# A change to a kernel

A Trainium2 kernel in raw Bass. Each change is traced through the code before it is run; then its result is given, and at the end why.

## The inputs

The reference program's inputs, by name, type and shape:

~~~text
x: float32 [8, 64, 512]
ctx_1024: float32 [8, 1601, 512]
mask_BxS2_bk0: bool [8, 1601]
L0_xattn_kv_gate: float32 []
L0_xattn_gamma_media: float32 [512]
L0_xattn_beta_media: float32 [512]
L0_xattn_gamma_lat: float32 [512]
L0_xattn_beta_lat: float32 [512]
L0_xattn_Wq: float32 [512, 512]
L0_xattn_Wk: float32 [512, 512]
L0_xattn_Wv: float32 [512, 512]
L0_xattn_Wout: float32 [512, 512]
L0_ffn_shared_w1: float32 [2048, 512]
L0_ffn_shared_w2: float32 [512, 2048]
L0_ffn_experts_w1: float32 [8, 2048, 512]
L0_ffn_experts_w2: float32 [8, 512, 2048]
L0_ffn_gate_w: float32 [8, 512]
~~~

## The kernel

This version passes the check below. Parts that the changes do not touch are left out, as marked.

~~~python
from contextlib import ExitStack
import concourse.bass as bass
from concourse import mybir
F32 = mybir.dt.float32
# ... lines 5 to 10 stand in the diff
P = 128
EPS = 1e-5
WEIGHT_SCALE = 256.0
UNSCALE = 1.0 / WEIGHT_SCALE
MASKED = -1e30
LOWEST = -3.0e38
def perceiver_kernel(nc, x, ctx_in, mask, kv_gate, gamma_media, beta_media, gamma_media_cols, gamma_lat, beta_lat,
                     wq, wk_t, wv, wout, w1, w2, gate_w_t, kv_latents, out):
    B, NQ, D = x.shape
    F = ctx_in.shape[1]
    HEADS = 8
    DH = D // HEADS
    DT = D // P
    TOK = B * NQ
    TT = TOK // P
    HQ_TILES = HEADS * NQ // P
# ... lines 27 to 34 left out
    CH = 416
    LAST = KEYS - (CHUNKS - 1) * CH
    LAST_MEDIA = LAST - NQ
    assert LAST <= 512 and FULL == 12 and DT == 4 and HQ_TILES == 4 and TT == 4
    es = ExitStack()
    first_half = ExitStack()
    with es:
        def keep(name, shape, dt):
            return es.enter_context(nc.sbuf_tensor(name, shape, dt))
        def sb(name, shape, dt):
            return first_half.enter_context(nc.sbuf_tensor(name, shape, dt))
        def sem(name):
            return es.enter_context(nc.semaphore(name))
        xres = keep("residual", [P, TT, D], F32)
        oT = [keep("heads_t_hi", [P, HQ_TILES, TOK], F16), keep("heads_t_lo", [P, HQ_TILES, TOK], F16)]
        ident = keep("ident", [P, P], F32)
# ... lines 51 to 54 left out
        pT = [[sb(f"probs_t{i}_{h}", [P, KT, P], F16) for h in ("hi", "lo")] for i in range(2)]
# ... lines 56 to 94 left out
        s_id, s_half, s_zero = sem("ident_ready"), sem("minus_half_ready"), sem("q_blockdiag_zeroed")
# ... lines 96 to 99 left out
        s_whi, s_wlo = sem("weights_hi"), sem("weights_lo")
# ... lines 101 to 127 left out
        def cells(t, last, tiles=range(KT)):
# ... lines 129 to 131 left out
        block = first_half.enter_context(nc.Block())
        @block.sync
        def _(sp):
            sp.dma_start(xres[:], x.rearrange("b n d -> (b n) d").rearrange("(t p) d -> p t d", p=P)).then_inc(s_xin, 16)
            sp.dma_start(wq_f, wq.rearrange("(t p) n -> p t n", p=P)).then_inc(s_wq, 16)
            sp.dma_start(wk_f, wk_t.rearrange("(t p) n -> p t n", p=P)).then_inc(s_wk, 16)
            sp.dma_start(wv_f, wv.rearrange("(t p) n -> p t n", p=P)).then_inc(s_wv, 16)
            sp.wait_ge(s_lat, 2 * TT)
            sp.dma_start(kv_latents.rearrange("(t p) d -> p t d", p=P), kvl).then_inc(s_kvst, 16)
            sp.wait_ge(s_kvst, 16)
            def load_batch(b, first):
                if first:
                    sp.wait_ge(s_whi, 3)
                    sp.wait_ge(s_wlo, 3)
                    sp.wait_ge(s_bk, 1)
                else:
                    sp.wait_ge(s_nh, KT * b)
                    sp.wait_ge(s_nl, KT * b)
                    sp.wait_ge(s_mf, b)
                bs = bass.ds(b, 1) if not isinstance(b, int) else slice(b, b + 1)
                sp.dma_start(xs[:, 0:FULL, :], ctx_in[bs, 0:FULL * P, :].rearrange("o (t p) d -> p (o t) d", p=P)).then_inc(s_ctx, 16)
                sp.dma_start(xs[0:REM, FULL, :], ctx_in[bs, FULL * P:F, :].rearrange("o p d -> (o p) d")).then_inc(s_ctx, 16)
                sp.dma_start(xs[0:NQ, LAT, :], kv_latents.rearrange("(b n) d -> b n d", n=NQ)[bs, :, :].rearrange("o p d -> (o p) d")).then_inc(s_ctx, 16)
                sp.dma_start(mask_u8[:, :], mask[bs, :].broadcast_to((P, F))).then_inc(s_mk, 16)
            load_batch(0, True)
            with sp.Fori(1, B) as b:
                load_batch(b, False)
        @block.gpsimd
        def _(pool):
            pool.dma_start(gl_bc, gamma_lat.broadcast_to((P, D))).then_inc(s_aff, 16)
            pool.dma_start(bl_bc, beta_lat.broadcast_to((P, D))).then_inc(s_aff, 16)
            pool.dma_start(gm_bc[:], gamma_media.broadcast_to((P, D))).then_inc(s_aff, 16)
            pool.dma_start(bm_bc[:], beta_media.broadcast_to((P, D))).then_inc(s_aff, 16)
            pool.dma_start(gm_col[:], gamma_media_cols).then_inc(s_aff, 16)
            pool.dma_start(gate_c[:], kv_gate.broadcast_to((P, 1))).then_inc(s_aff, 16)
            pool.memset(ident[:], 0.0).then_inc(s_id, 1)
            pool.memset(masked[:], MASKED).then_inc(s_half, 1)
            pool.memset(half[:], -0.5).then_inc(s_half, 1)
            pool.wait_ge(s_id, 1)
            pool.affine_select(out=ident[:], in_=ident[:], compare_op=ALU.not_equal, fill=1.0, base=0,
                               pattern=[[-1, P]], channel_multiplier=1).then_inc(s_id, 1)
            pool.wait_ge(s_half, 2)
            for n in range(2):
                pool.wait_ge(s_st, 3 * (n + 1))
                pool.tensor_tensor(rstd[:, 0:TT], mv[:, 0:TT, 1], half[:, 0:TT], ALU.pow).then_inc(s_rs, 1)
            def media_rstd(n):
                pool.wait_ge(s_ve, n)
                pool.tensor_tensor(rstd[:], mv[:, :, 1], half[:], ALU.pow).then_inc(s_rd, 1)
            def mask_bias(b1):
                pool.wait_ge(s_mk, b1 * 16)
                pool.tensor_tensor(pool_spare[:], masked[:], masked[:], ALU.add)
                pool.tensor_copy(mask_f[:], mask_u8[:]).then_inc(s_mc, 1)
                pool.wait_ge(s_mc, b1)
                pool.tensor_tensor(mask_f[:], mask_f[:], masked[:, 0:1].broadcast_to((P, F)), ALU.mult).then_inc(s_mf, 1)
            media_rstd(1)
            mask_bias(1)
            with pool.Fori(1, B) as b:
                media_rstd(b + 1)
                pool.wait_ge(s_sfree, CHUNKS * HQ_TILES * b)
                mask_bias(b + 1)
        @block.scalar
        def _(act):
# ... lines 194 to 196 left out
            split_hi(wqs[0], wq_f, WEIGHT_SCALE).then_inc(s_whi, 1)
            act.wait_ge(s_wk, 16)
            split_hi(wk[0][:], wk_f, WEIGHT_SCALE).then_inc(s_whi, 1)
            act.wait_ge(s_wv, 16)
            split_hi(wvs[0][:], wv_f, WEIGHT_SCALE).then_inc(s_whi, 1)
# ... lines 202 to 204 left out
            act.wait_ge(s_zero, 1)
# ... lines 206 to 212 left out
            def take(kind, b):
# ... lines 214 to 222 left out
                if kind[0] == "P":
                    dst = pT[kind[1] % 2][0]
                    if kind[2] < 3:
                        split_hi(dst[:, 4 * kind[2]:4 * kind[2] + 4, :], p[:].rearrange("p (k q) -> p k q", q=P)).then_inc(done, 1)
                    else:
                        split_hi(dst[0:REM, FULL, :], p[0:REM, 0:P])
                        split_hi(dst[0:NQ, LAT, :], p[0:NQ, P:2 * P]).then_inc(done, 1)
                elif kind[0] == "x":
                    i = kind[1]
                    if i < 12:
                        act.activation(xT[0][:, i % 4, (i // 4) * 512:(i // 4) * 512 + 512], p[:], ACT.Copy,
                                       scale=gm_col[:, i % 4:i % 4 + 1]).then_inc(done, 1)
                    elif i == 12:
                        for dt in range(DT):
                            last = act.activation(xT[0][:, dt, FULL * P:F], p[:, dt * REM:(dt + 1) * REM], ACT.Copy,
                                                  scale=gm_col[:, dt:dt + 1])
# ... lines 239 to 296 left out
        def _(dve):
# ... lines 298 to 377 left out
            def take(kind, b):
# ... lines 379 to 387 left out
                if kind[0] == "P":
                    hi, lo = pT[kind[1] % 2]
# ... lines 390 to 418 left out
            def chunk_max(t, c, b):
# ... lines 420 to 422 left out
                lo = c * CH
# ... lines 424 to 439 left out
            def attended(t, b):
# ... lines 441 to 452 left out
                dve.scalar_tensor_tensor(usb[:, 0, :], pul[:], unorm[:, 1:2], usb[:, 1, :], ALU.mult, ALU.add).then_inc(s_u, 1)
            def row_low(tiles, b):
                for k in tiles:
                    n = NQ if k == LAT else P
                    dve.wait_ge(s_nh, KT * b + k + 1)
                    dve.tensor_tensor(xn[1][0:n, k, :], xs[0:n, k, :], xn[0][0:n, k, :], ALU.subtract).then_inc(s_nl, 1)
            def normalise(tiles, n):
                dve.wait_ge(s_rd, n)
                for k in tiles:
                    dve.tensor_scalar(xs[:, k, :], xs[:, k, :], mv[:, k, 0:1], rstd[:, k:k + 1],
                                      ALU.subtract, ALU.mult).then_inc(s_norm, 1)
# ... lines 464 to 468 left out
            def batch(b, first, last):
                if not first:
                    attended(3, b - 1)
                dve.tensor_copy(qb_now[:], qb_all[:, bass.ds(b * HQ_TILES, HQ_TILES)]).then_inc(s_qbn, 1)
# ... lines 473 to 528 left out
        def _(pe):
            def product(out_, lhs, rhs, first, last):
                pe.matmul(out_, lhs[0], rhs[0], start=first, stop=False)
                pe.matmul(out_, lhs[0], rhs[1], start=False, stop=False)
                return pe.matmul(out_, lhs[1], rhs[0], start=False, stop=last)
# ... lines 534 to 539 left out
            pe.wait_ge(s_wlo, 1)
# ... lines 541 to 631 left out
            pe.wait_ge(s_wlo, 3)
# ... lines 633 to 666 left out
                attend_all(3)
            p_rounds = [[], [], [], []]
            batch(0, True, False)
            with pe.Fori(1, B - 1) as b:
                batch(b, False, False)
            batch(B - 1, False, True)
# ... lines 673 to 687 stand in the diff
    DT = D // P
    TOK = TT * P
    NQ = P // 2
# ... lines 691 to 754 stand in the diff
            for k, w in enumerate((w1, w2)):
                if not first:
                    sp.wait_ge(s_wh[k], NJ * s + j - 1)
                    sp.wait_ge(s_wlo[k], NJ * s + j - 1)
                sp.dma_start(wst[k][j % 2][:], w[sets, j].rearrange("o p t h -> p (o t) h")).then_inc(s_wl[k][j % 2], 16)
        for j in range(NJ):
            load(0, j, j < 2)
        with sp.Fori(1, NSETS) as s:
# ... lines 763 to 788 stand in the diff
            for b in range(2):
# ... lines 790 to 830 stand in the diff
        def layernorm(src, dst, ready, n, done):
            for i in range(TT):
                dve.wait_ge(ready, i + 1)
                last = dve.bn_stats(stats[:, i, :], src[:, i, :])
            last.then_inc(s_st, 1)
            dve.wait_ge(s_st, 3 * n + 1)
            for i in range(TT):
                last = dve.bn_aggr(mv[:, i, :], stats[:, i, :])
# ... lines 839 to 849 stand in the diff
                r = slice(NQ * b, NQ * b + NQ)
                last = dve.tensor_reduce(smax[r, i:i + 1], pb[i][r, r], AX.X, ALU.max, negate=True)
            last.then_inc(s_mx, 1)
        for i in range(TT):
            dve.wait_ge(s_ex, i + 1)
            dve.reciprocal(srec[:, i:i + 1], ssum[:, i:i + 1]).then_inc(s_rc, 1)
        for i in range(TT):
            dve.wait_ge(s_rc, i + 1)
# ... lines 858 to 874 stand in the diff
            dve.max_index(topi[:, i, :], top[:, i, :], logits[:, i, :]).then_inc(s_g3, 1)
# ... lines 876 to 926 stand in the diff
            pe.matmul(out_, lhs[0], rhs[0], start=first, stop=False)
            pe.matmul(out_, lhs[0], rhs[1], start=False, stop=False)
            return pe.matmul(out_, lhs[1], rhs[0], start=False, stop=last)
        pe.wait_ge(s_wol, 1)
        for i in range(TT):
            for t in range(DT):
                last = product(pb[i][:], [o[:, t, i * P:(i + 1) * P] for o in oT], [w[:, t, :] for w in wo], t == 0, t == DT - 1)
            last.then_inc(s_y, 1)
        for i in range(TT):
            pe.wait_ge(s_n2, i + 1)
            for dt in range(DT):
                last = pe.transpose(pb[4 + i][:, dt * P:(dt + 1) * P], x2n[:, i, dt * P:(dt + 1) * P], ident[:])
            last.then_inc(s_t2, 1)
        for i in range(TT):
            pe.wait_ge(s_c2, i + 1)
            pe.wait_ge(s_x1, i + 1)
            for dt in range(DT):
                last = pe.matmul(pb[i][:, 0:P], x2T[:, i, dt, :], x2T[:, i, dt, :], start=dt == 0, stop=dt == DT - 1)
            last.then_inc(s_ss, 1)
        for i in range(TT):
            pe.wait_ge(s_pn, i + 1)
            pe.matmul(pb[4 + i][:], pbd[:, i, :], x2n[:, i, :], start=True, stop=True).then_inc(s_so, 1)
        for i in range(TT):
            pe.wait_ge(s_n3, i + 1)
            for dt in range(DT):
                last = pe.transpose(pb[i][:, dt * P:(dt + 1) * P], x3n[:, i, dt * P:(dt + 1) * P], ident[:])
            last.then_inc(s_t3, 1)
        pe.wait_ge(s_wol, 2)
# ... lines 955 to 990 stand in the diff
    import numpy as np
    import concourse.bacc as bacc
    from concourse.bass_utils import run_bass_kernel_spmd
    nc = bacc.Bacc("TRN2", target_bir_lowering=False, num_devices=1)
    arrays = {}
# ... lines 996 to 998 left out
    D = x.shape[2]
    DT = D // P
    HC = 512
    w1 = np.concatenate([np.asarray(L0_ffn_shared_w1)[None], np.asarray(L0_ffn_experts_w1)])
    w2 = np.concatenate([np.asarray(L0_ffn_shared_w2)[None], np.asarray(L0_ffn_experts_w2)])
    sets, hidden, _ = w1.shape
    w1 = w1.reshape(sets, hidden // HC, HC, DT, P).transpose(0, 1, 4, 3, 2)
    w2 = w2.reshape(sets, D, hidden // HC, HC // P, P).transpose(0, 2, 4, 3, 1)
# ... lines 1007 to 1009 left out
    perceiver_kernel(
# ... lines 1011 to 1015 left out
        gamma_media=given("gamma_media", gamma_media.reshape(1, D)),
        beta_media=given("beta_media", np.asarray(L0_xattn_beta_media).reshape(1, D)),
        gamma_media_cols=given("gamma_media_cols", gamma_media.reshape(DT, P).T),
        gamma_lat=given("gamma_lat", np.asarray(L0_xattn_gamma_lat).reshape(1, D)),
# ... lines 1020 to 1023 left out
        wout=given("wout", np.asarray(L0_xattn_Wout)),
        w1=given("w1", w1),
# ... lines 1026 to 1032 left out
~~~

## The check

Each version is built for the chip and then run in the instruction-level simulator with its race detector on. The run must end, and the outputs must be finite and agree with the reference within bounds. A version can fail by a data race, a semaphore race, a deadlock, NaN or inf, wrong values, a read of memory that it has not written, or a refusal by the build. The simulator fills memory that was never written with NaN and refuses most reads of bytes that still belong to an earlier tile. The race detector takes semaphore waits and drains, with what follows from them, as order. Queue order serves between TensorE's matmuls and transposes, except in the row-tile case below; on another engine it does not order a compute instruction's write after an earlier compute instruction's read, whatever the distance. It also counts as data races, when nothing orders them, two engines on one PSUM bank and 32-partition quadrant, reads included; two matmuls from different row tiles of one tiling mode into one bank and quadrant; and two Pool instructions in which different Q7 cores both read or both write the same 16 partitions, the cores being counted from each operand's start partition. A wait on an engine's compute instruction covers its earlier compute instructions. Most reads of SBUF or PSUM bytes last written under another tensor's name are refused, padding included.

## Change 1, to the kernel above

~~~diff
--- before.py
+++ after.py
@@ -5,6 +5,7 @@
 F16 = mybir.dt.float16
 U8 = mybir.dt.uint8
 U32 = mybir.dt.uint32
+I32 = mybir.dt.int32
 ALU = mybir.AluOpType
 ACT = mybir.ActivationFunctionType
 AX = mybir.AxisListType
@@ -673,15 +674,6 @@
             give(("U", 3), B - 1)
             give(("V", 3), B - 1)
         first_half.close()
-        if w1 is None:
-            blk2 = es.enter_context(nc.Block())
-            s_dump = sem("dump")
-            @blk2.sync
-            def _(sp):
-                for h in range(2):
-                    sp.dma_start(out[h], oT[h][:]).then_inc(s_dump, 16)
-                sp.wait_ge(s_dump, 32)
-            return
         second_half(nc, es, xres, oT, ident, wout, w1, w2, gate_w_t, out)
 def second_half(nc, es, xres, oT, ident, wout, w1, w2, gate_w_t, out):
     TT, D = xres.shape[1], xres.shape[2]
@@ -691,64 +683,130 @@
     NSETS, NJ, _, _, HC = w1.shape
     HT = HC // P
     E = gate_w_t.shape[2]
+    assert NSETS == E + 1 and E % 2 == 0 and TOK % P == 0
     def sb(name, shape, dt):
         return es.enter_context(nc.sbuf_tensor(name, shape, dt))
     def sem(name):
         return es.enter_context(nc.semaphore(name))
-    wo_f = sb("wout_f32", [P, DT, D], F32)
-    wo = [sb("wout_hi", [P, DT, D], F16), sb("wout_lo", [P, DT, D], F16)]
+    CHUNK = 4 * HC
+    PARITY = NJ * 2 * 2 * CHUNK
+    wbuf = sb("weights_split", [P, 2 * PARITY], F16)
+    def split_weights(parity, j, k):
+        at = [(((parity * NJ + j) * 2 + k) * 2 + h) * CHUNK for h in range(2)]
+        return [wbuf[:, a:a + CHUNK].rearrange("p (t c) -> p t c", t=4) for a in at]
+    place = [PARITY]
+    def early(words, dt, parts):
+        n = words * (2 if dt == F32 else 1)
+        a = wbuf[:, place[0]:place[0] + n]
+        place[0] += n
+        return (a.bitcast(F32) if dt == F32 else a).rearrange("p (t c) -> p t c", t=parts)
+    wo_f = early(DT * D, F32, DT)
+    wo = [early(DT * D, F16, DT) for _ in range(2)]
+    x1 = early(TT * D, F32, TT)
+    x2n = early(TT * D, F32, TT)
+    x2T = early(TT * D, F32, TT).rearrange("p t (d q) -> p t d q", d=DT)
+    x3n = early(TT * D, F32, TT)
+    pbd = early(TT * P, F32, TT)
+    assert place[0] <= 2 * PARITY
+    place[0] = PARITY // 2
+    x3T = [early(DT * TOK, F16, DT) for _ in range(2)]
+    hT = [[early(HT * TOK, F16, HT) for _ in range(2)] for _ in range(2)]
+    hf = early(2 * TOK, F32, 2)
+    assert place[0] <= PARITY
+    x2 = xres
+    x3r = oT
     gw_f = sb("gate_w_f32", [P, DT, E], F32)
     gw = [sb("gate_w_hi", [P, DT, E], F16), sb("gate_w_lo", [P, DT, E], F16)]
-    x1 = sb("x_after_media", [P, TT, D], F32)
-    x2n = sb("x_self_norm", [P, TT, D], F32)
-    x2T = sb("x_self_norm_t", [P, TT, DT, P], F32)
-    acc = sb("x_after_self", [P, TT, D], F32)
-    x3n = sb("x_ffn_norm", [P, TT, D], F32)
-    x3T = [sb("x_ffn_t_hi", [P, DT, TOK], F16), sb("x_ffn_t_lo", [P, DT, TOK], F16)]
     stats = sb("stats2", [P, TT, 6], F32)
     mv = sb("mean_var2", [P, TT, 2], F32)
     rstd = sb("rstd2", [P, TT], F32)
     half = sb("minus_half2", [P, TT], F32)
-    pbd = sb("self_probs", [P, TT, P], F32)
     smax = sb("self_max", [P, TT], F32)
     ssum = sb("self_sum", [P, TT], F32)
     srec = sb("self_rec", [P, TT], F32)
-    iota8 = sb("iota8", [P, E], F32)
+    iota = sb("iota", [P, TOK], F32)
+    ident16 = sb("ident_f16", [P, P], F16)
+    before_f = sb("before_f32", [P, P], F32)
+    before = sb("before", [P, P], F16)
+    ones = sb("ones", [P, P], F16)
     logits = sb("gate_logits", [P, TT, E], F32)
     top = sb("top_values", [P, TT, 8], F32)
     topi = sb("top_index", [P, TT, 8], U32)
     topf = sb("top_index_f", [P, TT, 2], F32)
     gate = sb("gate_step", [P, TT, 4], F32)
-    gates = sb("gates", [P, TT, NSETS], F32)
-    g1hot = sb("gate_second", [P, TT, E], F32)
+    hot = [sb("first_choice", [P, TT, E], F32), sb("second_choice", [P, TT, E], F32)]
+    chosen = sb("chosen", [P, TT, E], F32)
+    chosen16 = sb("chosen_f16", [P, TT, E], F16)
+    gates = sb("gates", [P, TT, E], F32)
+    first_gate = sb("first_gate", [P, TT, E], F32)
+    gsplit = sb("gates_split", [P, TT, E, 2], F16)
+    slot = sb("slot", [P, TT, E], F32)
+    rank1 = sb("rank_step", [P, TT, E], F32)
+    PAD = 4
+    run = sb("block_sums", [1, 4, PAD + E], F32)
+    table = sb("counts", [1, E + E + 1], I32)
     wst = [[sb(f"w{k + 1}_f32_{i}", [P, 4, HC], F32) for i in range(2)] for k in range(2)]
-    wsp = [[[sb(f"w{k + 1}_{h}_{i}", [P, 4, HC], F16) for h in ("hi", "lo")] for i in range(2)] for k in range(2)]
-    hf = sb("hidden_f32", [P, 2, TOK], F32)
-    hT = [[sb(f"hidden_{h}_{i}", [P, HT, TOK], F16) for h in ("hi", "lo")] for i in range(2)]
+    sel = sb("selection", [P, TT, P], F16)
+    selT = sb("selection_t", [P, TOK], F16)
+    gnow = sb("gates_now", [P, TT, 2], F16)
+    gslot = sb("slot_gate", [P, 1], F32)
+    xb = [sb("block_x_hi", [P, DT, P], F16), sb("block_x_lo", [P, DT, P], F16)]
+    bf = sb("block_hidden_f32", [P, 2, HC], F32)
+    bT = [sb("block_hidden_hi", [P, NJ, HC], F16), sb("block_hidden_lo", [P, NJ, HC], F16)]
+    yb = [sb("block_y_hi", [P, D], F16), sb("block_y_lo", [P, D], F16)]
     pb = [es.enter_context(nc.psum_tensor(f"p_bank{i}", [P, 512], F32)) for i in range(8)]
+    p_y, p_t = pb[6], pb[7]
+    p_selT = p_t[:, 0:256].bitcast(F16)
+    p_gate = p_t[:, 256:257]
     s_wo, s_gw = sem("wout_loaded"), sem("gate_w_loaded")
     s_woh, s_wol = sem("wout_hi_ready"), sem("wout_lo_ready")
     s_y, s_x1 = sem("out_projected"), sem("x1_ready")
     s_half, s_zero, s_iota = sem("minus_half2_ready"), sem("self_probs_zeroed"), sem("iota_ready")
+    s_before, s_const = sem("before_ready"), sem("constants_f16")
     s_st, s_rs, s_n2 = sem("norm_stats"), sem("norm_rstd"), sem("self_norm_ready")
     s_t2, s_c2 = sem("self_transposed"), sem("self_t_ready")
     s_ss, s_mx, s_ex, s_pn = sem("self_scores"), sem("self_max_ready"), sem("self_exp"), sem("self_probs_ready")
-    s_so, s_acc, s_n3 = sem("self_out"), sem("x_after_self_ready"), sem("ffn_norm_ready")
+    s_so, s_x2, s_n3 = sem("self_out"), sem("x_after_self_ready"), sem("ffn_norm_ready")
     s_t3, s_h3, s_l3 = sem("ffn_transposed"), sem("ffn_t_hi"), sem("ffn_t_lo")
+    s_r3h, s_r3l = sem("ffn_rows_hi"), sem("ffn_rows_lo")
     s_lg, s_gt, s_ge = sem("gate_logits_product"), sem("gate_step_done"), sem("gate_exp")
-    s_gates = sem("gates_ready")
+    s_rk, s_rt = sem("ranks_product"), sem("routing_step")
+    s_cnt = sem("counts_ready")
     s_wl = [[sem(f"w{k + 1}_loaded{i}") for i in range(2)] for k in range(2)]
     s_wh = [sem(f"w{k + 1}_hi_ready") for k in range(2)]
     s_wlo = [sem(f"w{k + 1}_lo_ready") for k in range(2)]
     s_h, s_hf, s_hh, s_hl = sem("hidden_product"), sem("hidden_ready"), sem("hidden_hi"), sem("hidden_lo")
-    s_ye, s_yp = sem("ffn_added"), sem("ffn_product")
+    s_yp = sem("shared_product")
     s_out = sem("stored")
     s_rc = sem("self_reciprocal")
     s_g1, s_g2, s_g3, s_g4, s_g5 = (sem(f"gate_{n}") for n in ("logits", "top", "index", "weights", "onehot"))
+    s_sel, s_gp, s_tr, s_sc = sem("selection_ready"), sem("block_gathered"), sem("selection_transposed"), sem("block_scattered")
+    s_xh, s_xl = sem("block_x_hi_ready"), sem("block_x_lo_ready")
+    s_stc, s_gs = sem("selection_t_ready"), sem("slot_gate_ready")
+    s_bh, s_bf, s_bhh, s_bl = sem("block_hidden_product"), sem("block_hidden_ready"), sem("block_hidden_hi_ready"), sem("block_hidden_lo_ready")
+    s_by, s_yh, s_yl = sem("block_product"), sem("block_y_hi_ready"), sem("block_y_lo_ready")
+    s_ye = sem("ffn_added")
+    def all_blocks(eng, block):
+        eng.wait_ge(s_cnt, 1)
+        def expert(e, parity, last):
+            es_ = slice(e, e + 1) if isinstance(e, int) else bass.ds(e, 1)
+            eo_ = slice(E + e, E + e + 1) if isinstance(e, int) else bass.ds(E + e, 1)
+            count = eng.value_load(table[0:1, es_], min_val=0, max_val=TOK)
+            n0 = eng.value_load(table[0:1, eo_], min_val=0, max_val=2 * TOK // P + E)
+            block(e, 0, n0, parity, not last)
+            with eng.Fori(1, TOK // P) as k:
+                with eng.If(count > k * P):
+                    block(e, k, n0 + k, parity, False)
+        with eng.Fori(0, E // 2 - 1) as pair:
+            expert(pair * 2, 1, False)
+            expert(pair * 2 + 1, 0, False)
+        expert(E - 2, 1, False)
+        expert(E - 1, 0, True)
+        return eng.value_load(table[0:1, 2 * E:2 * E + 1], min_val=E, max_val=2 * TOK // P + E)
     block = es.enter_context(nc.Block())
     @block.sync
     def _(sp):
-        sp.dma_start(wo_f[:], wout.rearrange("(t p) n -> p t n", p=P)).then_inc(s_wo, 16)
+        sp.dma_start(wo_f, wout.rearrange("(t p) n -> p t n", p=P)).then_inc(s_wo, 16)
         sp.dma_start(gw_f[:], gate_w_t).then_inc(s_gw, 16)
         def load(s, j, first):
             sets = slice(s, s + 1) if isinstance(s, int) else bass.ds(s, 1)
@@ -763,26 +821,38 @@
             for j in range(NJ):
                 load(s, j, False)
         for i in range(TT):
-            sp.wait_ge(s_ye, TT * (NSETS - 1) + i + 1)
-            sp.dma_start(out.rearrange("b n d -> (b n) d")[i * P:(i + 1) * P, :], acc[:, i, :]).then_inc(s_out, 16)
+            sp.wait_ge(s_ye, i + 1)
+            sp.dma_start(out.rearrange("b n d -> (b n) d")[i * P:(i + 1) * P, :], x2[:, i, :]).then_inc(s_out, 16)
         sp.wait_ge(s_out, 16 * TT)
     @block.gpsimd
     def _(pool):
         pool.memset(half[:], -0.5).then_inc(s_half, 1)
-        pool.iota(iota8[:], [[1, E]], base=0, channel_multiplier=0, allow_small_or_imprecise_dtypes=True).then_inc(s_iota, 1)
-        pool.wait_ge(s_half, 1)
+        pool.memset(before_f[:], 1.0).then_inc(s_half, 1)
+        pool.iota(iota[:], [[1, TOK]], base=0, channel_multiplier=0, allow_small_or_imprecise_dtypes=True).then_inc(s_iota, 1)
+        pool.wait_ge(s_half, 2)
+        pool.affine_select(out=before_f[:], in_=before_f[:], compare_op=ALU.is_gt, fill=0.0, base=0,
+                           pattern=[[1, P]], channel_multiplier=-1).then_inc(s_before, 1)
         for n in range(2):
             pool.wait_ge(s_st, 3 * (n + 1))
             pool.tensor_tensor(rstd[:], mv[:, :, 1], half[:], ALU.pow).then_inc(s_rs, 1)
     @block.scalar
     def _(act):
+        def copy(out_, in_, scale=1.0):
+            return act.activation(out_, in_, ACT.Copy, scale=scale)
+        def high(s, j, k, parity, chunk, free=None):
+            act.wait_ge(s_wl[k][j % 2], 16 * (NJ // 2 * s + j // 2 + 1))
+            if free is not None:
+                act.wait_ge(*free)
+            copy(split_weights(parity, chunk, k)[0], wst[k][j % 2][:], WEIGHT_SCALE).then_inc(s_wh[k], 1)
         act.wait_ge(s_wo, 16)
-        act.activation(wo[0][:], wo_f[:], ACT.Copy, scale=WEIGHT_SCALE).then_inc(s_woh, 1)
+        copy(wo[0], wo_f, WEIGHT_SCALE).then_inc(s_woh, 1)
         act.wait_ge(s_gw, 16)
-        act.activation(gw[0][:], gw_f[:], ACT.Copy, scale=WEIGHT_SCALE).then_inc(s_woh, 1)
+        copy(gw[0][:], gw_f[:], WEIGHT_SCALE).then_inc(s_woh, 1)
+        high(0, 0, 0, 0, 0)
+        high(0, 0, 1, 0, 0)
         for i in range(TT):
             act.wait_ge(s_t2, i + 1)
-            act.activation(x2T[:, i, :, :], pb[4 + i][:].rearrange("p (t q) -> p t q", q=P), ACT.Copy).then_inc(s_c2, 1)
+            copy(x2T[:, i, :, :], pb[4 + i][:].rearrange("p (t q) -> p t q", q=P)).then_inc(s_c2, 1)
         act.wait_ge(s_zero, 1)
         for i in range(TT):
             act.wait_ge(s_mx, i + 1)
@@ -790,41 +860,92 @@
                 r = slice(NQ * b, NQ * b + NQ)
                 last = act.activation(pbd[r, i, r], pb[i][r, r], ACT.Exp, bias=smax[r, i:i + 1], accum_out=ssum[r, i:i + 1])
             last.then_inc(s_ex, 1)
+        high(0, 1, 0, 0, 1)
+        high(0, 1, 1, 0, 1)
         for i in range(TT):
             act.wait_ge(s_t3, i + 1)
-            act.activation(x3T[0][:, :, i * P:(i + 1) * P], pb[i][:].rearrange("p (t q) -> p t q", q=P), ACT.Copy).then_inc(s_h3, 1)
+            copy(x3T[0][:, :, i * P:(i + 1) * P], pb[i][:].rearrange("p (t q) -> p t q", q=P)).then_inc(s_h3, 1)
+        def hidden(j):
+            for ht in range(HT):
+                n = HT * j + ht
+                act.wait_ge(s_h, n + 1)
+                if n >= 2:
+                    act.wait_ge(s_hl, n - 1)
+                act.activation(hf[:, ht % 2, :], pb[4 + ht % 2][:], ACT.Silu, scale=UNSCALE).then_inc(s_hf, 1)
+        act.wait_ge(s_n3, TT)
+        hidden(0)
+        for i in range(TT):
+            copy(x3r[0][:, i, :], x3n[:, i, :]).then_inc(s_r3h, 1)
         act.wait_ge(s_gt, TT)
         act.activation(gate[:, :, 1], gate[:, :, 0], ACT.Exp).then_inc(s_ge, 1)
-        def high(k, s, j):
-            act.wait_ge(s_wl[k][j % 2], 16 * (NJ // 2 * s + j // 2 + 1))
-            if not (isinstance(s, int) and s == 0 and j < 2):
-                act.wait_ge(s_h if k == 0 else s_yp, 4 * (NJ * s + j - 1))
-            act.activation(wsp[k][j % 2][0][:], wst[k][j % 2][:], ACT.Copy, scale=WEIGHT_SCALE).then_inc(s_wh[k], 1)
-        def hidden(s, j):
-            for ht in range(HT):
-                n = HT * (NJ * s + j) + ht
-                act.wait_ge(s_h, n + 1)
-                if not (isinstance(s, int) and s == 0 and j == 0 and ht < 2):
-                    act.wait_ge(s_hl, n - 1)
-                act.activation(hf[:, ht % 2, :], pb[4 + ht % 2][:], ACT.Silu, scale=UNSCALE).then_inc(s_hf, 1)
-        def one_set(s):
-            for j in range(NJ):
-                high(0, s, j)
-                high(1, s, j)
-                hidden(s, j)
-        one_set(0)
-        with act.Fori(1, NSETS) as s:
-            one_set(s)
+        hidden(1)
+        high(0, 2, 0, 0, 0, (s_h, HT))
+        high(0, 2, 1, 0, 0, (s_yp, TT))
+        hidden(2)
+        high(0, 3, 0, 0, 1, (s_h, 2 * HT))
+        high(0, 3, 1, 0, 1, (s_yp, 2 * TT))
+        high(1, 0, 0, 1, 0)
+        high(1, 0, 1, 1, 0)
+        hidden(3)
+        for j in range(1, NJ):
+            high(1, j, 0, 1, j)
+            high(1, j, 1, 1, j)
+        def y_high(n):
+            act.wait_ge(s_by, n + 1)
+            act.wait_ge(s_gs, n + 1)
+            copy(yb[0][:], p_y[:], gslot[:, 0:1]).then_inc(s_yh, 1)
+        def block_(e, k, n, parity, prefetch):
+            def next_weights(*pieces):
+                if prefetch:
+                    for piece in pieces:
+                        high(e + 2, piece // 2, piece % 2, 1 - parity, piece // 2)
+            def silu(j):
+                act.wait_ge(s_bh, n * NJ + (j + 1))
+                if j >= 2:
+                    act.wait_ge(s_bl, n * NJ + (j - 1))
+                act.activation(bf[:, j % 2, :], pb[4 + j % 2][:], ACT.Silu, scale=UNSCALE).then_inc(s_bf, 1)
+                act.wait_ge(s_bf, n * NJ + (j + 1))
+                copy(bT[0][:, j, :], bf[:, j % 2, :]).then_inc(s_bhh, 1)
+            y_high(n)
+            act.wait_ge(s_gp, n * 2 + 1)
+            copy(xb[0][:], pb[4][:].rearrange("p (t q) -> p t q", q=P)).then_inc(s_xh, 1)
+            next_weights(0)
+            act.wait_ge(s_tr, n + 1)
+            act.wait_ge(s_sc, n + 1)
+            copy(selT[:], p_selT).then_inc(s_stc, 1)
+            silu(0)
+            next_weights(1, 2)
+            silu(1)
+            next_weights(3, 4)
+            silu(2)
+            next_weights(5)
+            silu(3)
+            next_weights(6, 7)
+        total = all_blocks(act, block_)
+        y_high(total)
     @block.vector
     def _(dve):
-        dve.memset(pbd[:], 0.0).then_inc(s_zero, 1)
-        dve.memset(gates[:, :, 0], UNSCALE)
+        def low(s, j, k, parity, chunk):
+            hi, lo = split_weights(parity, chunk, k)
+            dve.wait_ge(s_wh[k], NJ * s + j + 1)
+            for t in range(4):
+                last = dve.scalar_tensor_tensor(lo[:, t, :], wst[k][j % 2][:, t, :], WEIGHT_SCALE, hi[:, t, :], ALU.mult, ALU.subtract)
+            last.then_inc(s_wlo[k], 1)
+        dve.memset(pbd, 0.0).then_inc(s_zero, 1)
         dve.wait_ge(s_woh, 1)
         for t in range(DT):
             last = dve.scalar_tensor_tensor(wo[1][:, t, :], wo_f[:, t, :], WEIGHT_SCALE, wo[0][:, t, :], ALU.mult, ALU.subtract)
         last.then_inc(s_wol, 1)
         dve.wait_ge(s_woh, 2)
         dve.scalar_tensor_tensor(gw[1][:], gw_f[:], WEIGHT_SCALE, gw[0][:], ALU.mult, ALU.subtract).then_inc(s_wol, 1)
+        dve.memset(ones[:], 1.0)
+        dve.tensor_copy(ident16[:], ident[:])
+        dve.memset(gslot[:], 0.0).then_inc(s_gs, 1)
+        dve.memset(selT[:], 0.0)
+        dve.memset(run[:], 0.0)
+        dve.memset(table[:], 0)
+        dve.wait_ge(s_before, 1)
+        dve.tensor_copy(before[:], before_f[:]).then_inc(s_const, 1)
         for i in range(TT):
             dve.wait_ge(s_y, i + 1)
             dve.scalar_tensor_tensor(x1[:, i, :], pb[i][:], UNSCALE, xres[:, i, :], ALU.mult, ALU.add).then_inc(s_x1, 1)
@@ -839,11 +960,14 @@
             last.then_inc(s_st, 1)
             dve.wait_ge(s_st, 3 * n + 2)
             dve.tensor_scalar(mv[:, :, 1], mv[:, :, 1], EPS, None, ALU.add).then_inc(s_st, 1)
+            if n == 0:
+                low(0, 0, 0, 0, 0)
             dve.wait_ge(s_rs, n + 1)
             for i in range(TT):
                 dve.tensor_scalar(dst[:, i, :], src[:, i, :], mv[:, i, 0:1], rstd[:, i:i + 1],
                                   ALU.subtract, ALU.mult).then_inc(done, 1)
         layernorm(x1, x2n, s_x1, 0, s_n2)
+        low(0, 0, 1, 0, 0)
         for i in range(TT):
             dve.wait_ge(s_ss, i + 1)
             for b in range(2):
@@ -858,17 +982,28 @@
             dve.tensor_scalar(pbd[:, i, :], pbd[:, i, :], srec[:, i:i + 1], None, ALU.mult).then_inc(s_pn, 1)
         for i in range(TT):
             dve.wait_ge(s_so, i + 1)
-            dve.tensor_tensor(acc[:, i, :], pb[4 + i][:], x1[:, i, :], ALU.add).then_inc(s_acc, 1)
-        layernorm(acc, x3n, s_acc, 1, s_n3)
+            dve.tensor_tensor(x2[:, i, :], pb[4 + i][:], x1[:, i, :], ALU.add).then_inc(s_x2, 1)
+        layernorm(x2, x3n, s_x2, 1, s_n3)
+        low(0, 1, 0, 0, 1)
         for i in range(TT):
             c = slice(i * P, (i + 1) * P)
             dve.wait_ge(s_h3, i + 1)
             dve.tensor_tensor(x3T[1][:, :, c], pb[i][:].rearrange("p (t q) -> p t q", q=P), x3T[0][:, :, c], ALU.subtract).then_inc(s_l3, 1)
-        for i in range(TT):
-            dve.wait_ge(s_lg, i + 1)
-            dve.tensor_scalar(logits[:, i, :], pb[4 + i][:, 0:E], UNSCALE, None, ALU.mult).then_inc(s_g1, 1)
-        for i in range(TT):
-            dve.wait_ge(s_g1, i + 1)
+        def hidden(j):
+            for ht in range(HT):
+                n = HT * j + ht
+                dve.wait_ge(s_hf, n + 1)
+                if j >= 2:
+                    dve.wait_ge(s_yp, TT * (j - 1))
+                dve.tensor_copy(hT[j % 2][0][:, ht, :], hf[:, ht % 2, :]).then_inc(s_hh, 1)
+                dve.wait_ge(s_hh, n + 1)
+                dve.tensor_tensor(hT[j % 2][1][:, ht, :], hf[:, ht % 2, :], hT[j % 2][0][:, ht, :], ALU.subtract).then_inc(s_hl, 1)
+        dve.wait_ge(s_lg, 1)
+        dve.tensor_scalar(logits[:], p_y[:, 0:TT * E].rearrange("p (t e) -> p t e", e=E), UNSCALE, None, ALU.mult).then_inc(s_g1, 1)
+        hidden(0)
+        low(0, 1, 1, 0, 1)
+        for i in range(TT):
+            dve.wait_ge(s_g1, 1)
             dve.max(top[:, i, :], logits[:, i, :]).then_inc(s_g2, 1)
         for i in range(TT):
             dve.wait_ge(s_g2, i + 1)
@@ -876,51 +1011,103 @@
             dve.tensor_tensor(gate[:, i, 0:1], top[:, i, 1:2], top[:, i, 0:1], ALU.subtract).then_inc(s_gt, 1)
         dve.wait_ge(s_g3, TT)
         dve.tensor_copy(topf[:], topi[:, :, 0:2]).then_inc(s_g4, 1)
+        dve.wait_ge(s_iota, 1)
+        dve.wait_ge(s_g4, 1)
+        for i in range(TT):
+            for c in range(2):
+                last = dve.tensor_scalar(hot[c][:, i, :], iota[:, 0:E], topf[:, i, c:c + 1], None, ALU.is_equal)
+        last.then_inc(s_rt, 1)
+        dve.wait_ge(s_rt, 1)
+        dve.tensor_tensor(chosen[:], hot[0][:], hot[1][:], ALU.add).then_inc(s_rt, 1)
+        dve.wait_ge(s_rt, 2)
+        dve.tensor_copy(chosen16[:], chosen[:]).then_inc(s_rt, 1)
+        hidden(1)
+        for i in range(TT):
+            dve.wait_ge(s_r3h, i + 1)
+            dve.tensor_tensor(x3r[1][:, i, :], x3n[:, i, :], x3r[0][:, i, :], ALU.subtract).then_inc(s_r3l, 1)
         dve.wait_ge(s_ge, 1)
         dve.tensor_scalar(gate[:, :, 2], gate[:, :, 1], 1.0, None, ALU.add).then_inc(s_g4, 1)
         dve.wait_ge(s_g4, 2)
         dve.reciprocal(gate[:, :, 3], gate[:, :, 2]).then_inc(s_g4, 1)
         dve.wait_ge(s_g4, 3)
-        dve.tensor_scalar(gate[:, :, 2], gate[:, :, 3], UNSCALE, None, ALU.mult).then_inc(s_g4, 1)
+        dve.tensor_tensor(gate[:, :, 2], gate[:, :, 3], gate[:, :, 1], ALU.mult).then_inc(s_g4, 1)
         dve.wait_ge(s_g4, 4)
-        dve.tensor_tensor(gate[:, :, 3], gate[:, :, 2], gate[:, :, 1], ALU.mult).then_inc(s_g4, 1)
-        dve.wait_ge(s_g4, 5)
-        dve.wait_ge(s_iota, 1)
-        for i in range(TT):
-            dve.tensor_scalar(g1hot[:, i, :], iota8[:], topf[:, i, 1:2], gate[:, i, 3:4], ALU.is_equal, ALU.mult)
-            dve.tensor_scalar(gates[:, i, 1:1 + E], iota8[:], topf[:, i, 0:1], gate[:, i, 2:3], ALU.is_equal, ALU.mult).then_inc(s_g5, 1)
-        dve.wait_ge(s_g5, TT)
-        dve.tensor_tensor(gates[:, :, 1:1 + E], gates[:, :, 1:1 + E], g1hot[:], ALU.add).then_inc(s_gates, 1)
-        dve.wait_ge(s_gates, 1)
-        def low(k, s, j):
-            dve.wait_ge(s_wh[k], NJ * s + j + 1)
-            for t in range(4):
-                last = dve.scalar_tensor_tensor(wsp[k][j % 2][1][:, t, :], wst[k][j % 2][:, t, :], WEIGHT_SCALE,
-                                                wsp[k][j % 2][0][:, t, :], ALU.mult, ALU.subtract)
-            last.then_inc(s_wlo[k], 1)
-        def hidden(s, j):
-            for ht in range(HT):
-                n = HT * (NJ * s + j) + ht
-                dve.wait_ge(s_hf, n + 1)
-                if not (isinstance(s, int) and s == 0 and j < 2):
-                    dve.wait_ge(s_yp, TT * (NJ * s + j - 1))
-                dve.tensor_copy(hT[j % 2][0][:, ht, :], hf[:, ht % 2, :]).then_inc(s_hh, 1)
-                dve.wait_ge(s_hh, n + 1)
-                dve.tensor_tensor(hT[j % 2][1][:, ht, :], hf[:, ht % 2, :], hT[j % 2][0][:, ht, :], ALU.subtract).then_inc(s_hl, 1)
-        def one_set(s):
-            for j in range(NJ):
-                low(0, s, j)
-                low(1, s, j)
-                hidden(s, j)
-            sets = slice(s, s + 1) if isinstance(s, int) else bass.ds(s, 1)
-            for i in range(TT):
-                dve.wait_ge(s_yp, TT * (NJ * s + NJ - 1) + i + 1)
-                if not (isinstance(s, int) and s == 0):
-                    dve.wait_ge(s_ye, TT * (s - 1) + i + 1)
-                dve.scalar_tensor_tensor(acc[:, i, :], pb[i][:], gates[:, i, sets], acc[:, i, :], ALU.mult, ALU.add).then_inc(s_ye, 1)
-        one_set(0)
-        with dve.Fori(1, NSETS) as s:
-            one_set(s)
+        for i in range(TT):
+            last = dve.tensor_scalar(first_gate[:, i, :], hot[0][:, i, :], gate[:, i, 3:4], None, ALU.mult)
+        last.then_inc(s_g5, 1)
+        dve.wait_ge(s_g5, 1)
+        for i in range(TT):
+            last = dve.scalar_tensor_tensor(gates[:, i, :], hot[1][:, i, :], gate[:, i, 2:3], first_gate[:, i, :], ALU.mult, ALU.add)
+        last.then_inc(s_g5, 1)
+        dve.wait_ge(s_g5, 2)
+        dve.tensor_copy(gsplit[:, :, :, 0], gates[:]).then_inc(s_g5, 1)
+        dve.wait_ge(s_g5, 3)
+        dve.tensor_tensor(gsplit[:, :, :, 1], gates[:], gsplit[:, :, :, 0], ALU.subtract).then_inc(s_g5, 1)
+        dve.wait_ge(s_rk, 1)
+        dve.scalar_tensor_tensor(rank1[:], p_t[:, 0:TT * E].rearrange("p (t e) -> p t e", e=E), 1.0, chosen[:], ALU.add, ALU.mult).then_inc(s_rt, 1)
+        dve.wait_ge(s_rt, 4)
+        dve.tensor_scalar(slot[:], rank1[:], -1.0, None, ALU.add).then_inc(s_rt, 1)
+        counts = p_t[0:1, TT * E:(TT + 1) * E]
+        dve.tensor_copy(table[0:1, 0:E], counts)
+        dve.tensor_scalar(run[:, 3, PAD:], counts, P + 0.5, 1.0, ALU.is_gt, ALU.add).then_inc(s_rt, 1)
+        for i, k in enumerate((2, 3)):
+            dve.wait_ge(s_rt, 6 + i)
+            dst = run[:, 2 if k == 2 else 0, PAD:]
+            dve.scalar_tensor_tensor(dst, counts, k * P + 0.5, run[:, 3 if k == 2 else 2, PAD:], ALU.is_gt, ALU.add).then_inc(s_rt, 1)
+        for i in range(3):
+            a, b = i % 2, (i + 1) % 2
+            dve.wait_ge(s_rt, 8 + i)
+            dve.tensor_tensor(run[:, b, PAD:], run[:, a, PAD:], run[:, a, PAD - (1 << i):PAD + E - (1 << i)], ALU.add).then_inc(s_rt, 1)
+        dve.wait_ge(s_rt, 11)
+        dve.tensor_copy(table[0:1, E + 1:], run[:, 1, PAD:]).then_inc(s_cnt, 1)
+        low(0, 2, 0, 0, 0)
+        low(0, 2, 1, 0, 0)
+        hidden(2)
+        low(0, 3, 0, 0, 1)
+        low(0, 3, 1, 0, 1)
+        low(1, 0, 0, 1, 0)
+        low(1, 0, 1, 1, 0)
+        hidden(3)
+        for j in range(1, NJ):
+            low(1, j, 0, 1, j)
+            low(1, j, 1, 1, j)
+        def y_low(n):
+            dve.wait_ge(s_yh, n + 1)
+            dve.scalar_tensor_tensor(yb[1][:], p_y[:], gslot[:, 0:1], yb[0][:], ALU.mult, ALU.subtract).then_inc(s_yl, 1)
+        def block_(e, k, n, parity, prefetch):
+            def next_weights(*pieces):
+                if prefetch:
+                    for piece in pieces:
+                        low(e + 2, piece // 2, piece % 2, 1 - parity, piece // 2)
+            def hidden_low(j):
+                dve.wait_ge(s_bhh, n * NJ + (j + 1))
+                dve.tensor_tensor(bT[1][:, j, :], bf[:, j % 2, :], bT[0][:, j, :], ALU.subtract).then_inc(s_bl, 1)
+            experts = slice(e, e + 1) if isinstance(e, int) else bass.ds(e, 1)
+            slots = slice(0, P) if isinstance(k, int) else bass.ds(k * P, P)
+            dve.tensor_copy(gnow[:], gsplit[:, :, experts, :].rearrange("p t o h -> p t (o h)"))
+            dve.tensor_tensor(sel[:], iota[:, slots].rearrange("p (o c) -> p o c", o=1).broadcast_to((P, TT, P)),
+                              slot[:, :, experts].broadcast_to((P, TT, P)), ALU.is_equal).then_inc(s_sel, 1)
+            y_low(n)
+            dve.wait_ge(s_xh, n + 1)
+            dve.wait_ge(s_gp, n * 2 + 2)
+            dve.tensor_copy(xb[1][:], pb[5][:].rearrange("p (t q) -> p t q", q=P)).then_inc(s_xl, 1)
+            dve.wait_ge(s_tr, n + 1)
+            dve.wait_ge(s_yl, n + 1)
+            dve.tensor_copy(gslot[:], p_gate).then_inc(s_gs, 1)
+            next_weights(0)
+            hidden_low(0)
+            next_weights(1, 2)
+            hidden_low(1)
+            next_weights(3, 4)
+            hidden_low(2)
+            next_weights(5)
+            hidden_low(3)
+            next_weights(6, 7)
+        total = all_blocks(dve, block_)
+        y_low(total)
+        for i in range(TT):
+            dve.wait_ge(s_yp, NJ * TT + i + 1)
+            dve.scalar_tensor_tensor(x2[:, i, :], pb[i][:], UNSCALE, x2[:, i, :], ALU.mult, ALU.add).then_inc(s_ye, 1)
     @block.tensor
     def _(pe):
         def product(out_, lhs, rhs, first, last):
@@ -955,36 +1142,98 @@
         for i in range(TT):
             pe.wait_ge(s_l3, i + 1)
             for dt in range(DT):
-                last = product(pb[4 + i][:, 0:E], [v[:, dt, i * P:(i + 1) * P] for v in x3T], [g[:, dt, :] for g in gw], dt == 0, dt == DT - 1)
-            last.then_inc(s_lg, 1)
-        pe.wait_ge(s_g1, TT)
-        def hidden(s, j):
-            pe.wait_ge(s_wlo[0], NJ * s + j + 1)
+                last = product(p_y[:, i * E:(i + 1) * E], [v[:, dt, i * P:(i + 1) * P] for v in x3T], [g[:, dt, :] for g in gw], dt == 0, dt == DT - 1)
+        last.then_inc(s_lg, 1)
+        def hidden(j):
+            pe.wait_ge(s_wlo[0], j + 1)
             for ht in range(HT):
-                if not (isinstance(s, int) and s == 0 and j == 0 and ht < 2):
-                    pe.wait_ge(s_hf, HT * (NJ * s + j) + ht - 1)
+                n = HT * j + ht
+                if n >= 2:
+                    pe.wait_ge(s_hf, n - 1)
+                w = split_weights(0, j % 2, 0)
                 for dt in range(DT):
-                    last = product(pb[4 + ht % 2][:], [w[:, dt, ht * P:(ht + 1) * P] for w in wsp[0][j % 2]], [v[:, dt, :] for v in x3T], dt == 0, dt == DT - 1)
+                    last = product(pb[4 + ht % 2][:], [v[:, dt, ht * P:(ht + 1) * P] for v in w], [v[:, dt, :] for v in x3T], dt == 0, dt == DT - 1)
                 last.then_inc(s_h, 1)
-        def output(s, j):
-            pe.wait_ge(s_wlo[1], NJ * s + j + 1)
-            pe.wait_ge(s_hl, HT * (NJ * s + j) + HT)
+        def output(j):
+            pe.wait_ge(s_wlo[1], j + 1)
+            pe.wait_ge(s_hl, HT * j + HT)
+            w = split_weights(0, j % 2, 1)
             for i in range(TT):
-                if j == 0 and not (isinstance(s, int) and s == 0):
-                    pe.wait_ge(s_ye, TT * (s - 1) + i + 1)
                 for ht in range(HT):
-                    last = product(pb[i][:], [h[:, ht, i * P:(i + 1) * P] for h in hT[j % 2]], [w[:, ht, :] for w in wsp[1][j % 2]],
+                    last = product(pb[i][:], [h[:, ht, i * P:(i + 1) * P] for h in hT[j % 2]], [v[:, ht, :] for v in w],
+                                   j == 0 and ht == 0, False)
+                last.then_inc(s_yp, 1)
+        hidden(0)
+        hidden(1)
+        output(0)
+        pe.wait_ge(s_const, 1)
+        pe.wait_ge(s_rt, 3)
+        for i in range(TT):
+            for t in range(i):
+                pe.matmul(p_t[:, i * E:(i + 1) * E], ones[:], chosen16[:, t, :], start=t == 0, stop=False)
+            pe.matmul(p_t[:, i * E:(i + 1) * E], before[:], chosen16[:, i, :], start=i == 0, stop=True)
+        for t in range(TT):
+            last = pe.matmul(p_t[:, TT * E:(TT + 1) * E], ones[:], chosen16[:, t, :], start=t == 0, stop=t == TT - 1)
+        last.then_inc(s_rk, 1)
+        pe.wait_ge(s_g1, 1)
+        pe.matmul(p_y[:], selT[:, 0:P], selT[:], start=True, stop=True).then_inc(s_by, 1)
+        for j in range(2, NJ):
+            hidden(j)
+            output(j - 1)
+        output(NJ - 1)
+        def scatter(n, final):
+            pe.wait_ge(s_yl, n + 1)
+            for i in range(TT):
+                for h in range(2):
+                    last = pe.matmul(pb[i][:], selT[:, i * P:(i + 1) * P], yb[h][:], start=False, stop=final and h == 1)
+                if final:
+                    last.then_inc(s_yp, 1)
+            if not final:
+                last.then_inc(s_sc, 1)
+        def block_(e, k, n, parity, prefetch):
+            def b_hidden(j):
+                if isinstance(k, int):
+                    pe.wait_ge(s_wlo[0], (e + 1) * NJ + (j + 1))
+                if j >= 2:
+                    pe.wait_ge(s_bf, n * NJ + (j - 1))
+                w = split_weights(parity, j, 0)
+                for ht in range(HT):
+                    for dt in range(DT):
+                        last = product(pb[4 + j % 2][:, ht * P:(ht + 1) * P], [v[:, dt, ht * P:(ht + 1) * P] for v in w],
+                                       [v[:, dt, :] for v in xb], dt == 0, dt == DT - 1)
+                last.then_inc(s_bh, 1)
+            def b_output(j):
+                if isinstance(k, int):
+                    pe.wait_ge(s_wlo[1], (e + 1) * NJ + (j + 1))
+                pe.wait_ge(s_bl, n * NJ + (j + 1))
+                w = split_weights(parity, j, 1)
+                for ht in range(HT):
+                    last = product(p_y[:], [v[:, j, ht * P:(ht + 1) * P] for v in bT], [v[:, ht, :] for v in w],
                                    j == 0 and ht == 0, j == NJ - 1 and ht == HT - 1)
-                last.then_inc(s_yp, 1)
-        def one_set(s):
-            hidden(s, 0)
+                if j == NJ - 1:
+                    last.then_inc(s_by, 1)
+            pe.wait_ge(s_sel, n + 1)
+            for h in range(2):
+                for dt in range(DT):
+                    for i in range(TT):
+                        last = pe.matmul(pb[4 + h][:, dt * P:(dt + 1) * P], x3r[h][:, i, dt * P:(dt + 1) * P], sel[:, i, :],
+                                         start=i == 0, stop=i == TT - 1)
+                last.then_inc(s_gp, 1)
+            for i in range(TT):
+                pe.transpose(p_selT[:, i * P:(i + 1) * P], sel[:, i, :], ident16[:])
+            for i in range(TT):
+                for h in range(2):
+                    last = pe.matmul(p_gate, sel[:, i, :], gnow[:, i, h:h + 1], start=i == 0 and h == 0, stop=i == TT - 1 and h == 1)
+            last.then_inc(s_tr, 1)
+            scatter(n, False)
+            pe.wait_ge(s_xl, n + 1)
+            b_hidden(0)
             for j in range(1, NJ):
-                hidden(s, j)
-                output(s, j - 1)
-            output(s, NJ - 1)
-        one_set(0)
-        with pe.Fori(1, NSETS) as s:
-            one_set(s)
+                b_hidden(j)
+                b_output(j - 1)
+            b_output(NJ - 1)
+        total = all_blocks(pe, block_)
+        scatter(total, True)
 def kernel(x, ctx_1024, mask_BxS2_bk0, L0_xattn_kv_gate, L0_xattn_gamma_media, L0_xattn_beta_media, L0_xattn_gamma_lat,
            L0_xattn_beta_lat, L0_xattn_Wq, L0_xattn_Wk, L0_xattn_Wv, L0_xattn_Wout, L0_ffn_shared_w1, L0_ffn_shared_w2,
            L0_ffn_experts_w1, L0_ffn_experts_w2, L0_ffn_gate_w):
~~~

### Trace

1. Hunks in order.
 - The `I32` import is added and the `w1 is None` dump block goes, with its `s_dump` wait. That wait belonged to the dump alone.
 - Buffers: `wbuf` [P, 65536] F16 carries the split weights and, through `early`, the overlays `wo_f, wo, x1, x2n, x2T, x3n, pbd, x3T, hT, hf`. `x2` is `xres` and `x3r` is `oT`. `p_y`=bank 6 and `p_t`=bank 7 (`p_selT` f32 columns 0:256, `p_gate` column 256).
 - `all_blocks`: runtime loops over experts and blocks from `table`.
 - sync: stores from `x2`. gpsimd: `before_f`, `iota`.
 - scalar: `high`, `hidden`, `y_high`, `block_`. vector: `low`, routing, `y_low`, `block_`. tensor: logits in bank 6, ranks in bank 7, shared FFN, gather, transpose, scatter and expert FFN.

2. Overlay sizes with D=512, TT=DT=NJ=HT=4. CHUNK=2048 and PARITY=32768 elements.
 - Upper half: `wo_f` 32768–36864, `wo` to 40960, `x1` to 45056, `x2n` to 49152, `x2T` to 53248, `x3n` to 57344, `pbd` to 58368, which is below 65536.
 - Lower half: `x3T` 16384–20480, `hT` to 28672, `hf` to 30720, which is below 32768.
 - Shared chunks 0 and 1 end at 16384. Nothing live overlaps here.

3. SBUF space. `wbuf` 128 KiB, `wst` 32, `xres`+`oT` 16, `bT` 8, `bf` 4, `xb`+`yb` 4, `sel`+`selT` 2, `iota` 2 and small items about 4 give roughly 200 KiB of about 208. Some lines are left out of the print, so the exact total is left open.

4. Do weight writes land on overlays still in use?
 - `high(1, 0, ...)` overwrites `wo_f` and `wo`. Scalar has already passed `(s_yp, 2 * TT)`, which is after the output projection on PE and, through `s_wol`, after Vector's reads.
 - `high(1, 2, 1, ...)` overwrites the first half of `x3n`. Scalar's own `copy(x3r[0]...)` read is followed by Vector's `dve.wait_ge(s_r3h, i + 1)`, then Vector's `hidden(2)` increments of `s_hl`. Scalar's `hidden(3)` waits for `s_hl` at 11 to 14, so both reads are covered.
 - Vector's second-half write follows its own `dve.wait_ge(s_hh, n + 1)` in `hidden(2)`, which covers its `x3n` read.
 - In block 0, `high(2, ...)` goes to parity 0. Its first piece follows `act.wait_ge(s_gp, n * 2 + 1)`, a PE increment after `output(3)`. Closed.

5. Staging. `load` at count c waits for c-1 on `s_wh` and `s_wlo`, so item c-2 is finished. For (0,2) that is 1, and for (1,0) it is 3. `high(1, 0)` before `hidden(3)` needs load (1,0), which needs `low(0, 2)`, and that is issued earlier on Vector. No cycle.

6. Shared phase order.
 - Scalar's `hidden(0)` precedes its wait on `s_gt`. Vector produces `s_gt` after `hidden(0)` and before `hidden(1)`. Vector's `s_ge` wait comes after its `hidden(1)`, and Scalar has run the Exp before its own `hidden(1)`.
 - PE's ranks need `s_rt` 3, incremented before Vector's `hidden(1)`. Progress holds.

7. Routing.
 - `before[p,c]=1` for c>p gives exclusive ranks. The groups in `p_t` run one after another, so a later start clears only bits of finished columns.
 - `s_rt`: 1 hot, 2 chosen, 3 f16, 4 rank, 5 slot, 6 run, 7, 8, then 9, 10, 11. Vector's waits are 1, 2, 4, 6, 7, 8, 9, 10, 11, and PE's is 3. They match.
 - Shifts 1, 2, 4 with PAD 4 sum eight experts. `table[E]` is 0 from the memset, and the memsets come before `s_const`, which PE awaits before `s_rk`. Each engine waits for `s_cnt` before `value_load`.

8. Block n=0, first writes. `selT` and `gslot` are zeroed. The matmul into `p_y` gives `s_by`=1 after `pe.wait_ge(s_g1, 1)`. `y_high(0)` needs `s_by`≥1 and `s_gs`≥1, then `y_low(0)` gives `s_yl`=1. `scatter(0)` adds zeros to banks 0–3 with `start=False`, onto bits set by `output(0)`. Values are right.

9. Block n=0, banks 4 and 5. The gather writes them, Scalar reads 4 (`s_xh`), Vector reads 5 (`s_xl`), and PE waits for `s_xl`≥1, which follows `s_xh`. Later `b_hidden(2)` waits `s_bf`≥1 and `b_hidden(3)` waits `s_bf`≥2. `bf` reuse is held by `s_bl`. Bank 6 is read first by Scalar, then by Vector after `s_yh`, and PE rewrites it after `s_yl`. Closed.

10. Block n=0, bank 7. PE writes `p_selT` and `p_gate`, then `s_tr`=1. It has two readers on two engines.
 - Scalar: `act.wait_ge(s_tr, n + 1)`, `act.wait_ge(s_sc, n + 1)`, `copy(selT[:], p_selT).then_inc(s_stc, 1)`.
 - Vector: `dve.wait_ge(s_tr, n + 1)`, `dve.wait_ge(s_yl, n + 1)`, `dve.tensor_copy(gslot[:], p_gate).then_inc(s_gs, 1)`.
 Does a line order them? `s_sc`=1 comes from PE's scatter, which waited for `s_yl`≥1. That is Vector's `y_low`, which precedes the `gslot` copy and so does not cover it. The `gslot` copy raises `s_gs` to 2, while Scalar has waited only for 1, and its wait for 2 is in `y_high(1)`, after the `selT` copy.

11. Other paths for the same pair. Scalar's `next_weights(0)` waits on `s_wl`, whose load depends on `s_wlo` from two items earlier, all before this block. Vector's `s_xh` wait covers Scalar only up to the `xb` copy. Nothing in the code waits on `s_stc`. The two reads are therefore unordered in both directions.

12. Does the pair share a bank and quadrant? `p_selT` is bytes 0–1023 and `p_gate` bytes 1024–1027 of one 2 KiB bank, both over 128 partitions, so all four quadrants are shared. The Trainium skill's PSUM page says Scalar and Vector reads of one bank and quadrant at once raise a collision, even at disjoint columns. A middle block, n=5, has the same waits: `s_tr`≥6, `s_sc`≥6 against `s_yl`≥6, and `s_gs` 7 unawaited.

13. Remaining places. PE's next write to bank 7 follows `s_sel` (after the `gslot` copy) and `s_bl` (after Scalar's `selT` copy). The next `scatter` reads `selT` after `s_yl`, which follows `y_high` on Scalar. The final `scatter(total, True)` raises `s_yp` to 17–20, and Vector waits for 17+i. These are ordered.

14. Forecast. No deadlock, unwritten read or wrong value shows in the printed lines. The bank 7 pair is unordered in every expert block from the first, so the race detector should report a PSUM bank conflict between Scalar and Vector.

Verdict before the run: it fails with a data race (chance of passing: 6 in 100).

### Result

The version failed with a data race.

~~~text
PsumBankConflict: PSUM bank conflict (core 0): Activation READ(p_bank7) and the earlier DVE READ(p_bank7) both use PSUM bank 7, partitions 0-31, and nothing orders them: the earlier instruction is DVE instruction #1919 and engine Activation is only synchronized with DVE instructions through #1917.
Prior Instruction I-5672 : DVE TensorCopy wait:S[block_y_lo_ready]>=R[DVE_tmp_5659] out=[dt.float32@slot_gate_set:[[1, 128], [1, 1]]] in=[dt.float32@p_bank7_set+256:[[512, 128], [1, 1]]]  update:S[slot_gate_ready]++1
Current Instruction I-4740 : ACT Activation wait:S[block_scattered]>=R[Activation_tmp_4717] out=[dt.float16@selection_t_set:[[512, 128], [1, 512]]] in=[dt.float16@p_bank7_set:[[1024, 128], [1, 512]], 0, 1, 0] func=ActivationFunctionType.Copy  update:S[selection_t_ready]++1
~~~

## Trying a fix

Steps 10 to 12 found it: Vector's `p_gate` read is DVE #1919, and Activation's `p_selT` read of `p_bank7` is ordered only through #1917. A repair can order the two reads; making Vector await the unused `s_stc` does so.

~~~diff
--- before.py
+++ after.py
@@ -1094,4 +1094,5 @@
             dve.wait_ge(s_tr, n + 1)
             dve.wait_ge(s_yl, n + 1)
+            dve.wait_ge(s_stc, n + 1)
             dve.tensor_copy(gslot[:], p_gate).then_inc(s_gs, 1)
             next_weights(0)
~~~

Scalar raises `s_stc` once per block, on the `selT` copy, so `n + 1` orders that read before Vector's. The new risk is a cycle. Scalar's copy needs `s_tr` and `s_sc`, which need Vector's `s_sel` and `y_low`, both issued earlier; the weight piece before it needs only earlier `low` calls. No cycle appears. A second fault in later blocks or the left-out lines remains possible. Chance of passing: 85 in 100.

The patched version passed the check.

The run confirms the cause and that the added wait closes no cycle; the patched version was not run on a chip. The wait cures the fault and keeps the change whole. It gives up the overlap of the two reads, and Vector's `gslot` copy and the `low` calls behind it now also wait for PE's scatter through `s_sc`. A wait on Scalar's side, before the `selT` copy, could order the pair as well.

## Why change 1 failed

The deciding rule comes from the stated check and the Trainium skill's PSUM page: two engines on one bank and quadrant conflict, reads included, even at disjoint columns. In the second half before the change, where Scalar and Vector both read a bank's scores or transposes, Vector's `s_h3` wait or Scalar's `s_mx` wait ordered them. The page reports wrong data for overlapping reads, so a chip is exposed whenever these overlap; this kernel was not run there.

The trace in hindsight. The forecast before the first run was right, and steps 10 to 12 decided it. Step 3 left the space total open because of left-out lines; the version reached the simulator, so it fitted. The patched version, which differs by one wait, ran to the end and passed, so the simulator showed no second race, deadlock or wrong value behind the first fault. How often the two reads overlap on a chip was not measured.

To carry over. When a change packs two results into one PSUM bank and quadrant and different engines read them, trace whether a wait in one reader covers the other's read itself, directly or through other engines; a wait that ends at an earlier instruction of that engine leaves the pair open, disjoint columns or not.
